# A change to a kernel

A Trainium2 kernel in raw Bass. Each change is traced through the code before it is run; then its result is given, and at the end why.

## The inputs

From the reference program:

~~~python
kernel_name = 'mk_adj_preln_d1_adj_r2_899ddf'
_drawn_inputs = setup_inputs
def setup_inputs(seed: int=0):
    np.random.seed(seed)
    _w = jnp.asarray
    def _rec_inputs():
        import jax
        import jax.numpy as jnp
        _gk = jax.random.key(seed)
        x = 7.22e-05 + 1 * jax.random.normal(jax.random.fold_in(_gk, 1), (4096, 512), jnp.float32)
        _a = jax.random.bernoulli(jax.random.fold_in(_gk, 2), 0.000976562, (4096, 4096))
        _af = _a.astype(jnp.float32)
        adj = _af
        return (x, adj)
    x, adj = _rec_inputs()
    def _L0_gnn_setup():
        import jax, jax.numpy as jnp
        import numpy as np
        N = 4096
        D = 512
        key = jax.random.key(seed)
        ks = jax.random.split(key, 13)
        w_scale = 1.0 / np.sqrt(D)
        inp = {'query': jax.random.normal(ks[0], (N, D), dtype=jnp.float32), 'key': jax.random.normal(ks[1], (N, D), dtype=jnp.float32), 'value': jax.random.normal(ks[2], (N, D), dtype=jnp.float32), 'adj_matrix': jax.random.randint(ks[3], (N, N), 0, 2).astype(jnp.float32), 'Wq': jax.random.normal(ks[4], (D, D), dtype=jnp.float32) * w_scale, 'bq': jax.random.normal(ks[5], (D,), dtype=jnp.float32) * 0.01, 'Wk': jax.random.normal(ks[6], (D, D), dtype=jnp.float32) * w_scale, 'bk': jax.random.normal(ks[7], (D,), dtype=jnp.float32) * 0.01, 'Wv': jax.random.normal(ks[8], (D, D), dtype=jnp.float32) * w_scale, 'bv': jax.random.normal(ks[9], (D,), dtype=jnp.float32) * 0.01, 'Wm': jax.random.normal(ks[10], (D, D), dtype=jnp.float32) * w_scale, 'bm': jax.random.normal(ks[11], (D,), dtype=jnp.float32) * 0.01}
        return inp
    _L0_gnn_all = _L0_gnn_setup()
    _L0_gnn_in = {k: v for k, v in _L0_gnn_all.items() if k in ('key', 'value', 'Wq', 'bq', 'Wk', 'bk', 'Wv', 'bv', 'Wm', 'bm')}
    del _L0_gnn_all
    return {'x': x, 'adj': adj, 'L0_gnn_key': _L0_gnn_in['key'], 'L0_gnn_value': _L0_gnn_in['value'], 'L0_gnn_Wq': _L0_gnn_in['Wq'], 'L0_gnn_bq': _L0_gnn_in['bq'], 'L0_gnn_Wk': _L0_gnn_in['Wk'], 'L0_gnn_bk': _L0_gnn_in['bk'], 'L0_gnn_Wv': _L0_gnn_in['Wv'], 'L0_gnn_bv': _L0_gnn_in['bv'], 'L0_gnn_Wm': _L0_gnn_in['Wm'], 'L0_gnn_bm': _L0_gnn_in['bm']}
def setup_inputs(seed=0):
    import zlib
    import numpy as np
    out = dict(_drawn_inputs(seed))
    spreads = {}
    factors = {'L0_gnn_bq': 45.838, 'L0_gnn_bk': 64.0, 'L0_gnn_bv': 6.794, 'L0_gnn_bm': 6.348}
    for name, (base, spread) in spreads.items():
        noise = np.random.default_rng([zlib.crc32(name.encode()), seed]).standard_normal(out[name].shape)
        drawn = base * np.exp(spread * noise) if base else spread * noise
        out[name] = jnp.asarray(drawn.astype(out[name].dtype))
    for name, factor in factors.items():
        out[name] = (out[name] * factor).astype(out[name].dtype)
    return out
~~~

## The kernel

This version passes the check below. Parts that the changes do not touch are left out, as marked.

~~~python
from contextlib import ExitStack
import concourse.bass as bass
from concourse import mybir
F32 = mybir.dt.float32
BF16 = mybir.dt.bfloat16
U32 = mybir.dt.uint32
I32 = mybir.dt.int32
ALU = mybir.AluOpType
ACT = mybir.ActivationFunctionType
AX = mybir.AxisListType
P = 128
MASKED = -1e9
THRESHOLD = 1e-5
EPS = 1e-5
TOP = 8
SLOTS = TOP
REST = 2 * TOP
FAR = 1000
GROUPS = 4
def graph_attention(nc, x, adj, keyT, valueT, kv, wq, wk, wv, wmT, bq, bk, bv, bm, records, out):
    N, D = x.shape
    T = N // P
    C = D // P
    W = 512
    J = N // W
    G = W // P
    INV = 1.0 / float(N) ** 0.5
    GW = N // GROUPS
    PARTS = 2
    SCAN = 2 * GROUPS + 8
    DOTS = SLOTS + 9
    HALF = SLOTS // 2
    assert N % (2 * P) == 0 and D == W and T > 6 and C * PARTS == 8
    with ExitStack() as ctx:
        def sb(name, shape, dt=F32):
            return ctx.enter_context(nc.sbuf_tensor(name, shape, dt))
        def sem(name):
            return ctx.enter_context(nc.semaphore(name))
# ... lines 39 to 47 left out
        half = sb("half", [P, 1])
# ... lines 49 to 53 left out
        edges = [edges_kv[:, b * SLOTS:(b + 1) * SLOTS, :] for b in range(2)]
# ... lines 55 to 73 left out
        x_bias = [sb(f"x_bias{b}", [P, D]) for b in range(2)]
        out_t = [sb(f"out_t{b}", [P, D]) for b in range(2)]
# ... lines 76 to 95 left out
        record = [sb(f"record{b}", [P, REST + 1], U32) for b in range(2)]
# ... lines 97 to 99 left out
        before = sb("before", [P, P])
# ... lines 101 to 119 left out
        bank = [ctx.enter_context(nc.psum_tensor(f"bank{i}", [P, W], F32)) for i in range(8)]
        p_turn, p_proj, p_shift, p_place, p_ctx, p_out, p_turn_ctx, p_spare = bank
        p_scores_weights = [p_place, p_out, p_turn_ctx, p_spare]
        p_out_weights = [p_out, p_turn_ctx, p_spare, p_ctx]
        weights_in = sem("weights_in")
        late_weights_in = sem("late_weights_in")
# ... lines 126 to 148 left out
        mask_checked = sem("mask_checked")
        columns_made = sem("columns_made")
        used_made = sem("used_made")
        place_summed = sem("place_summed")
        place_made = sem("place_made")
        flagged_made = sem("flagged_made")
        recorded = [sem(f"recorded{b}") for b in range(2)]
        edges_in = [[sem(f"edges_in{b}_{h}") for h in range(2)] for b in range(2)]
        dot_step = sem("dot_step")
        max_made = sem("max_made")
        exp_made = sem("exp_made")
        weights_made = sem("weights_made")
        diag_made = sem("diag_made")
        ctx_summed = sem("ctx_summed")
        ctx_made = sem("ctx_made")
        ctx_turned = sem("ctx_turned")
        ctxT_made = sem("ctxT_made")
        out_summed = sem("out_summed")
        out_read = sem("out_read")
        x_bias_made = sem("x_bias_made")
        out_made = sem("out_made")
        out_stored = [sem(f"out_stored{b}") for b in range(2)]
        rest_listed = sem("rest_listed")
        rest_in = sem("rest_in")
        rest_edges_in = [sem(f"rest_edges_in{h}") for h in range(2)]
        rest_used = sem("rest_used")
        rest_stored = sem("rest_stored")
        verdict_step = sem("verdict_step")
        verdict_summed = sem("verdict_summed")
        verdict_made = sem("verdict_made")
        below = out_t[1]
        d_probs_T = x_t[1], x_bias[1]
        d_names = ("keys_in values_in x_in adj_in x_used adj_used stats_step stats_made rstd_made h_made turned "
                   "turn_read q_summed q_made scores_summed scores_read mask_step max_made exp_made probs_turned "
                   "probs_read ctx_summed ctx_made out_summed out_made out_stored").split()
        d = {name: sem(f"d_{name}") for name in d_names}
        p_scores, p_probs = (p_place, p_out), (p_turn_ctx, p_spare)
        def if_dense(eng):
            eng.wait_ge(verdict_made, 1)
            return eng.If(eng.value_load(verdict_i[0:1, 0:1], min_val=0, max_val=1) < 1)
        def dense_sync(sp):
            with if_dense(sp):
                sp.dma_start(keys_T[:, :, :], keyT.rearrange("(k p) n -> p k n", p=P)).then_inc(d["keys_in"], 16)
                sp.dma_start(values[:, :, :], kv[:, D:2 * D].rearrange("(t p) n -> p t n", p=P)).then_inc(d["values_in"], 16)
                sp.sem_inc(d["out_stored"], 16)
                with sp.Fori(0, T) as t:
                    row = sp.snap(t * P)
                    sp.wait_ge(d["x_used"], t + 1)
                    sp.dma_start(x_t[0][:, :], x[bass.ds(row, P), :]).then_inc(d["x_in"], 16)
                    sp.wait_ge(d["adj_used"], t + 1)
                    sp.dma_start(adj_t[:, :], adj[bass.ds(row, P), :]).then_inc(d["adj_in"], 16)
                    sp.wait_ge(d["out_made"], t + 1)
                    sp.dma_start(out[bass.ds(row, P), :], out_t[0][:, :]).then_inc(d["out_stored"], 16)
                sp.wait_ge(d["out_stored"], 16 * T + 16)
        def dense_gpsimd(pool):
            with if_dense(pool), pool.Fori(0, T) as t:
                pool.wait_ge(d["stats_made"], t + 1)
                nc.gpsimd.tensor_tensor(rstd[:, :], var_eps[:, :], half[:, :], ALU.pow).then_inc(d["rstd_made"], 1)
        def dense_scalar(act):
            def read_turned(to, n):
                act.wait_ge(d["turned"], n)
                nc.scalar.copy(to[:, :, :], p_turn[:, :].rearrange("p (c n) -> p c n", c=C)).then_inc(d["turn_read"], 1)
            with if_dense(act), act.Fori(0, T) as t:
                act.wait_ge(d["stats_made"], t + 1)
                nc.scalar.activation(h_t[:, :], x_t[0][:, :], ACT.Relu, bias=neg_mean[:, :]).then_inc(d["h_made"], 1)
                read_turned(hT, 3 * t + 1)
                read_turned(ctxT, 3 * t + 2)
                for j in range(J):
                    act.wait_ge(d["scores_summed"], J * t + j + 1)
                    nc.scalar.activation(scores[:, j * W:(j + 1) * W], p_scores[j % 2][:, :], ACT.Identity,
                                         bias=shift[:, :], scale=INV).then_inc(d["scores_read"], 1)
                act.wait_ge(d["max_made"], t + 1)
                nc.scalar.activation(scores[:, :], scores[:, :], ACT.Exp, bias=neg_max[:, :],
                                     accum_out=row_sum[:, :]).then_inc(d["exp_made"], 1)
                read_turned(ctxT, 3 * t + 3)
        def dense_vector(dve):
            STATS, MASKS = 3, 4 * J + 1
            with if_dense(dve):
                dve.sem_inc(d["x_used"], 1)
                dve.sem_inc(d["adj_used"], 1)
                with dve.Fori(0, T) as t:
                    alone(dve, (d["x_in"], 16 * t + 16))
                    nc.vector.bn_stats(stats[:, :], x_t[0][:, :]).then_inc(d["stats_step"], 1)
                    alone(dve, (d["stats_step"], STATS * t + 1))
                    nc.vector.bn_aggr(mean_var[:, :], stats[:, :]).then_inc(d["stats_step"], 1)
                    dve.wait_ge(d["stats_step"], STATS * t + 2)
                    nc.vector.tensor_scalar(neg_mean[:, :], mean_var[:, 0:1], -1.0, None, ALU.mult).then_inc(d["stats_step"], 1)
                    nc.vector.tensor_scalar(var_eps[:, :], mean_var[:, 1:2], EPS, None, ALU.add).then_inc(d["stats_made"], 1)
                    dve.wait_ge(d["q_summed"], t + 1)
                    dve.wait_ge(d["rstd_made"], t + 1)
                    nc.vector.scalar_tensor_tensor(q_t[:, :], p_proj[:, :], rstd[:, :], b_scores[:, :],
                                                   ALU.mult, ALU.add).then_inc(d["q_made"], 1)
                    nc.vector.scalar_tensor_tensor(shift[:, :], p_shift[:, 0:1], rstd[:, :], b_shift[:, :],
                                                   ALU.mult, ALU.add).then_inc(d["q_made"], 1)
                    dve.wait_ge(d["adj_in"], 16 * t + 16)
                    for j in range(J):
# ... lines 245 to 253 left out
                        dve.wait_ge(d["mask_step"], n + 3)
                        nc.vector.tensor_tensor(own, own, below[:, :], ALU.add).then_inc(d["mask_step"], 1)
                    dve.wait_ge(d["mask_step"], MASKS * t + 4 * J)
                    nc.vector.tensor_scalar(mean_var[:, 0:1], shift[:, :], 1.0, None, ALU.mult).then_inc(d["adj_used"], 1)
# ... lines 258 to 265 left out
                    dve.wait_ge(d["ctx_made"], 2 * t + 1)
                    dve.wait_ge(d["ctx_summed"], t + 1)
                    nc.vector.tensor_scalar(ctx_t[:, :], p_ctx[:, :], inv_sum[:, :], None, ALU.mult).then_inc(d["ctx_made"], 1)
                    nc.vector.tensor_tensor(x_bias[0][:, :], x_t[0][:, :], b_out[:, :], ALU.add).then_inc(d["x_used"], 1)
                    dve.wait_ge(d["x_used"], t + 2)
                    dve.wait_ge(d["out_summed"], t + 1)
                    dve.wait_ge(d["out_stored"], 16 * t + 16)
                    nc.vector.tensor_tensor(out_t[0][:, :], p_proj[:, :], x_bias[0][:, :], ALU.add).then_inc(d["out_made"], 1)
        def dense_tensor(pe):
            def turn(source, into, count):
                for c in range(C):
                    last = nc.tensor.transpose(into[:, c * P:(c + 1) * P], source[:, c * P:(c + 1) * P], ident[:, :])
                last.then_inc(count, 1)
            with if_dense(pe):
                pe.wait_ge(d["keys_in"], 16)
                pe.wait_ge(d["values_in"], 16)
                with pe.Fori(0, T) as t:
# ... lines 283 to 303 left out
                    for j in range(J):
# ... lines 305 to 309 left out
                        for g in range(G):
                            last = nc.tensor.matmul(p_ctx[:, :], d_probs_T[j % 2][:, g * P:(g + 1) * P],
                                                    values[:, j * G + g, :],
                                                    start=(j == 0 and g == 0), stop=(j == J - 1 and g == G - 1))
                    last.then_inc(d["ctx_summed"], 1)
                    pe.wait_ge(d["ctx_made"], 2 * t + 2)
                    turn(ctx_t, p_turn, d["turned"])
                    pe.wait_ge(d["turn_read"], 3 * t + 3)
                    for c in range(C):
                        last = nc.tensor.matmul(p_proj[:, :], ctxT[:, c, :], w_out[:, c, :], start=(c == 0), stop=(c == C - 1))
                    last.then_inc(d["out_summed"], 1)
        block = ctx.enter_context(nc.Block())
        LAST = T - 1
        PRODUCTS = 2 * C + 4
        def alone(eng, *waits):
            waits = [(semaphore, value if isinstance(value, int) else eng.to_reg(value)) for semaphore, value in waits]
            eng.wait_ge(consts_made, 1)
            for semaphore, value in waits:
                eng.wait_ge(semaphore, value)
        @block.sync
        def _(sp):
            def load_x(t, b):
                sp.dma_start(x_t[b][:, :], x[bass.ts(t, P), :]).then_inc(x_in[b], 16)
            def load_mask(t, b):
                sp.dma_start(mask[b], adj[bass.ts(t, P), :]).then_inc(mask_in[b], 16)
# ... lines 335 to 344 left out
            def load_part(i):
                src = valueT[i // PARTS * P:(i // PARTS + 1) * P, i % PARTS * (N // PARTS):(i % PARTS + 1) * (N // PARTS)]
                sp.dma_start(part[i], src).then_inc(part_in[i], 16)
# ... lines 348 to 353 left out
            def next_mask(t, b):
                sp.wait_ge(mask_scanned, t - 1)
                sp.wait_ge(mask_checked, t - 1)
                load_mask(t, b)
            def next_x(t, b):
                sp.wait_ge(x_bias_made, t - 1)
                sp.wait_ge(h_made, t - 1)
                load_x(t, b)
            def store(t, b):
                sp.wait_ge(out_made, t + 1)
                sp.dma_start(out[bass.ts(t, P), :], out_t[b][:, :]).then_inc(out_stored[b], 16)
            next_mask(2, 0)
            sp.wait_ge(x_kept, 1)
# ... lines 367 to 388 left out
            for b in range(2):
                sp.wait_ge(recorded[b], 16 * (T // 2))
            sp.dma_start(record[0][:, :], records).then_inc(rest_listed, 16)
            store(T - 2, 0)
            store(T - 1, 1)
            for b in range(2):
                sp.wait_ge(out_stored[b], 16 * (T // 2) + 16)
            sp.wait_ge(rest_stored, 16)
            dense_sync(sp)
        @block.gpsimd
        def _(pool):
            for tile, value in ((ident, 0.0), (ones, 1.0), (before, 1.0), (half, -0.5), (expected, 1.0),
                                (flagged, 0.0), (masked[0], MASKED), (masked[1], MASKED)):
                nc.gpsimd.memset(tile[:], value).then_inc(zeros_made, 1)
# ... lines 403 to 405 left out
            nc.gpsimd.iota(blank[:, :], pattern=[[0, REST + 1]], base=N, channel_multiplier=0).then_inc(zeros_made, 1)
            made = 8 + GROUPS + 2
            pool.wait_ge(zeros_made, made)
            nc.gpsimd.memset(expected[:, :, TOP - 1:TOP], 2.0).then_inc(zeros_made, 1)
            nc.gpsimd.affine_select(out=ident[:, :], in_=ident[:, :], compare_op=ALU.not_equal, fill=1.0,
                                    base=0, pattern=[[-1, P]], channel_multiplier=1).then_inc(zeros_made, 1)
            nc.gpsimd.affine_select(out=before[:, :], in_=before[:, :], compare_op=ALU.is_gt, fill=0.0,
                                    base=0, pattern=[[1, P]], channel_multiplier=-1).then_inc(zeros_made, 1)
            pool.wait_ge(zeros_made, made + 3)
            nc.gpsimd.affine_select(out=before[:, :], in_=before[:, :], compare_op=ALU.not_equal, fill=-float(FAR),
                                    base=0, pattern=[[1, P]], channel_multiplier=-1).then_inc(zeros_made, 1)
            pool.wait_ge(zeros_made, made + 4)
            nc.gpsimd.memset(half[:, :], -0.5).then_inc(consts_made, 1)
            nc.gpsimd.memset(edges[0], 0.0).then_inc(zeros_made, 1)
            def make_rstd(t):
                pool.wait_ge(stats_made, t + 1)
                nc.gpsimd.tensor_tensor(rstd[:, :], var_eps[:, :], half[:, :], ALU.pow).then_inc(rstd_made, 1)
            def gather_slot(into, column, arrived):
                nc.gpsimd.indirect_dma_start(
                    out=into, out_offset=None, in_=kv, in_offset=bass.IndirectOffsetOnAxis(ap=column, axis=0),
                    bounds_check=N - 1, oob_is_err=False).then_inc(arrived, 16)
            def gather(t, b, *free):
                alone(pool, (columns_made, t + 1), *free)
                for s in range(SLOTS):
                    gather_slot(edges[b][:, s, :], record[b][:, s:s + 1], edges_in[b][s // HALF])
            def add_bias(t, b):
                if not (isinstance(t, int) and t < 2):
                    pool.wait_ge(out_made, t - 1)
                nc.gpsimd.tensor_tensor(x_bias[b][:, :], x_t[b][:, :], b_out[:, :], ALU.add).then_inc(x_bias_made, 1)
            def finish(t, b):
                pool.wait_ge(out_read, t + 1)
                pool.wait_ge(x_bias_made, t + 1)
                nc.gpsimd.tensor_tensor(out_t[b][:, :], out_t[b][:, :], x_bias[b][:, :], ALU.add).then_inc(out_made, 1)
            def note(t, b):
                alone(pool, (place_made, t + 1))
                nc.gpsimd.indirect_dma_start(
                    out=records, out_offset=bass.IndirectOffsetOnAxis(ap=place_of[b][:, :], axis=0),
                    in_=record[b][:, :], in_offset=None,
                    bounds_check=P - 1, oob_is_err=False).then_inc(recorded[b], 16)
            def keep_x(t):
                pool.wait_ge(h_made, t + 1)
                nc.gpsimd.tensor_copy(x_bias[t][:, :], x_t[t][:, :]).then_inc(x_kept, 1)
            make_rstd(0)
            keep_x(0)
            pool.wait_ge(zeros_made, made + 5)
            gather(0, 0)
            pool.wait_ge(blank_in, 16)
            note(0, 0)
            pool.wait_ge(q_made, 2)
            make_rstd(1)
            keep_x(1)
            pool.wait_ge(parts_summed, 4)
            gather(1, 1)
            note(1, 1)
            pool.wait_ge(late_weights_in, 48)
            pool.wait_ge(products_read, 2 * C + 3)
            nc.gpsimd.tensor_tensor(b_out[:, :], b_out[:, :], bm_wide, ALU.add).then_inc(bias_done, 1)
            pool.wait_ge(bias_done, 1)
            pool.wait_ge(x_kept, 2)
            for t in range(2):
                nc.gpsimd.tensor_tensor(x_bias[t][:, :], x_bias[t][:, :], b_out[:, :], ALU.add).then_inc(x_bias_made, 1)
            make_rstd(2)
            gather(2, 0, (ctx_summed, 1))
            note(2, 0)
            def step(u, b):
                t = 2 * u + b
                finish(t - 2, b)
                make_rstd(t + 1)
                add_bias(t, b)
                gather(t + 1, 1 - b, (ctx_summed, t))
                note(t + 1, 1 - b)
            with pool.Fori(1, T // 2 - 1) as u:
                step(u, 0)
                step(u, 1)
            step(T // 2 - 1, 0)
            finish(LAST - 2, 1)
            add_bias(LAST, 1)
            pool.wait_ge(rest_listed, 16)
            pool.wait_ge(h_made, LAST)
            nc.gpsimd.indirect_dma_start(
                out=x_t[0][:, :], out_offset=None, in_=x,
                in_offset=bass.IndirectOffsetOnAxis(ap=record[0][:, REST:REST + 1], axis=0),
                bounds_check=N - 1, oob_is_err=False).then_inc(rest_in, 16)
            pool.wait_ge(mask_scanned, T)
            pool.wait_ge(mask_checked, T)
            for s in range(SLOTS, REST):
                gather_slot(rest_edges[1][:, s - SLOTS, :], record[0][:, s:s + 1], rest_edges_in[1])
            pool.wait_ge(ctx_summed, LAST)
            for s in range(SLOTS):
                gather_slot(rest_edges[0][:, s, :], record[0][:, s:s + 1], rest_edges_in[0])
            finish(LAST - 1, 0)
            make_rstd(T)
            pool.wait_ge(rest_in, 16)
            add_bias(T, 0)
            finish(LAST, 1)
            finish(T, 0)
            pool.wait_ge(out_made, T + 1)
            for b in range(2):
                pool.wait_ge(out_stored[b], 16 * (T // 2) + 16)
            nc.gpsimd.indirect_dma_start(
                out=out, out_offset=bass.IndirectOffsetOnAxis(ap=record[0][:, REST:REST + 1], axis=0),
                in_=out_t[0][:, :], in_offset=None,
                bounds_check=N - 1, oob_is_err=False).then_inc(rest_stored, 16)
            pool.wait_ge(rest_stored, 16)
            dense_gpsimd(pool)
        @block.scalar
        def _(act):
            def make_h(t, b):
                act.wait_ge(stats_made, t + 1)
                nc.scalar.activation(h_t[:, :], x_t[b][:, :], ACT.Relu, bias=neg_mean[:, :]).then_inc(h_made, 1)
            def turn_h(t):
                act.wait_ge(h_turned, t + 1)
                nc.scalar.copy(hT[:, :, :], p_turn[:, :].rearrange("p (c n) -> p c n", c=C)).then_inc(hT_made, 1)
            def check_mask(u, b):
                act.wait_ge(mask_in[b], 16 * u + 16)
                nc.scalar.activation(junk, mask[b], ACT.Relu, scale=-1.0,
                                     accum_out=negatives[:, bass.ds(2 * u + b, 1)]).then_inc(mask_checked, 1)
            def read_ctx(t):
                act.wait_ge(ctx_turned, t + 1)
                nc.scalar.copy(ctxT[:, :, :], p_turn_ctx[:, :].rearrange("p (c n) -> p c n", c=C)).then_inc(ctxT_made, 1)
            def exponentials(t, masked_t, e):
                act.wait_ge(max_made, t + 1)
                nc.scalar.activation(e[:, :], masked_t[:, :], ACT.Exp, bias=neg_max[:, :]).then_inc(exp_made, 1)
            def diagonals(t, slots):
                act.wait_ge(weights_made, t + 1)
                if not (isinstance(t, int) and t == 0):
                    act.wait_ge(ctx_summed, t)
                for s in range(slots):
                    ins = nc.scalar.activation(diag[:, s, :], ident[:, :], ACT.Copy, scale=weight[:, s:s + 1])
                    if (s + 1) % (slots // 2) == 0:
                        ins.then_inc(diag_made, 1)
            def sum_part(i):
                act.wait_ge(part_in[i], 16)
                act.wait_ge(mask_checked, 2 if i < 6 else 3)
                if i >= 2:
                    act.wait_ge(parts_summed, i - 1)
                nc.scalar.activation(junk[:, i % 2 * (N // PARTS):(i % 2 + 1) * (N // PARTS)], part[i], ACT.Identity,
                                     accum_out=part_sums[:, i // PARTS, i % PARTS:i % PARTS + 1]).then_inc(parts_summed, 1)
            def read_product(into, c, banks, before):
                act.wait_ge(products, before + c + 1)
                nc.scalar.copy(into[:, c, :], banks[c][:, :]).then_inc(products_read, 1)
            act.wait_ge(consts_made, 1)
            act.wait_ge(weights_in, 16 * 5)
            wide = [out_t[0], out_t[1]]
            for i, b in enumerate((0, 2)):
                for c in range(C):
                    nc.scalar.activation(wide[i][:, c * P:(c + 1) * P], ones[:, :], ACT.Copy,
                                         scale=bias_cols[:, b, c:c + 1]).then_inc(wide_made, 1)
            make_h(0, 0)
            read_product(w_scores, 0, p_scores_weights, 0)
            check_mask(0, 0)
# ... lines 557 to 566 left out
            turn_h(1)
            def read_out(t, u, b):
                act.wait_ge(out_summed, t + 1)
                act.wait_ge(out_stored[b], 16 * u + 16)
                nc.scalar.copy(out_t[b][:, :], p_out[:, :]).then_inc(out_read, 1)
            for i in range(1, 4):
                sum_part(i)
# ... lines 574 to 595 left out
            exponentials(1, masked[0], e_t[0])
            def step(u, b):
                t = 2 * u + b
                diagonals(t - 1, SLOTS)
                read_out(t - 2, u - 1, b)
                check_mask(u + b, 1 - b)
                make_h(t + 1, 1 - b)
                turn_h(t + 1)
                read_ctx(t - 1)
                exponentials(t, masked[0], e_t[0])
            with act.Fori(1, T // 2 - 1) as u:
                step(u, 0)
                step(u, 1)
            step(T // 2 - 1, 0)
            diagonals(LAST - 1, SLOTS)
            read_out(LAST - 2, T // 2 - 2, 1)
            read_ctx(LAST - 1)
            exponentials(LAST, masked[0], e_t[0])
            make_h(T, 0)
            turn_h(T)
            diagonals(LAST, SLOTS)
            read_out(LAST - 1, T // 2 - 1, 0)
            read_ctx(LAST)
            read_out(LAST, T // 2 - 1, 1)
            exponentials(T, masked[1], e_t[1])
            diagonals(T, REST)
            read_ctx(T)
            read_out(T, T // 2, 0)
            dense_scalar(act)
        @block.vector
        def _(dve):
            def row_stats(t, b, *loaded):
                alone(dve, *loaded)
                nc.vector.bn_stats(stats[:, :], x_t[b][:, :]).then_inc(stats_step, 1)
            def mean_and_var(t):
                alone(dve, (stats_step, 3 * t + 1))
                nc.vector.bn_aggr(mean_var[:, :], stats[:, :]).then_inc(stats_step, 1)
            def mean_out(t):
                dve.wait_ge(stats_step, 3 * t + 2)
                if not (isinstance(t, int) and t == 0):
                    dve.wait_ge(h_made, t)
                    dve.wait_ge(rstd_made, t)
                nc.vector.tensor_scalar(neg_mean[:, :], mean_var[:, 0:1], -1.0, None, ALU.mult).then_inc(stats_step, 1)
            def var_out(t):
                nc.vector.tensor_scalar(var_eps[:, :], mean_var[:, 1:2], EPS, None, ALU.add).then_inc(stats_made, 1)
            def find_largest(b, g):
                nc.vector.max(cand[:, g, :], mask[b][:, g * GW:(g + 1) * GW]).then_inc(scan_step, 1)
            def find_columns(t, b):
                alone(dve, (scan_step, SCAN * t + GROUPS))
                for g in range(GROUPS):
                    ins = nc.vector.max_index(where[:, g, :], cand[:, g, :], mask[b][:, g * GW:(g + 1) * GW])
                    ins.then_inc(scan_step if g < GROUPS - 1 else mask_scanned, 1)
            def make_keys(t):
                dve.wait_ge(mask_scanned, t + 1)
                nc.vector.tensor_tensor(key_of[:, :, :], group_top[:, :, :], where[:, :, :], ALU.subtract).then_inc(scan_step, 1)
                nc.vector.tensor_tensor(is_expected[:, :, :], cand[:, :, :], expected[:, :, :], ALU.is_equal).then_inc(scan_step, 1)
            def keep_edges(t):
                n = SCAN * t + 2 * GROUPS - 1
                dve.wait_ge(scan_step, n + 1)
                nc.vector.scalar_tensor_tensor(edge_key[:, :, :], cand[:, :, :], 0.0, key_of[:, :, :],
                                               ALU.is_gt, ALU.mult).then_inc(scan_step, 1)
                dve.wait_ge(scan_step, n + 2)
                nc.vector.tensor_tensor(odd_all[:, bass.ds(t, 1), :].rearrange("p a n -> p (a n)"),
                                        is_expected[:, :, :].rearrange("p g n -> p (g n)"),
                                        cand[:, :, :].rearrange("p g n -> p (g n)"), ALU.not_equal).then_inc(scan_step, 1)
            def first_top(t):
                alone(dve, (scan_step, SCAN * t + 2 * GROUPS + 2))
                nc.vector.max(top_key[:, 0:TOP], edge_key[:, :, :]).then_inc(scan_step, 1)
            def drop_top(t):
                alone(dve, (scan_step, SCAN * t + 2 * GROUPS + 4))
                nc.vector.match_replace(later_key[:, :, :], top_key[:, 0:TOP], edge_key[:, :, :], 0.0).then_inc(scan_step, 1)
            def second_top(t):
                alone(dve, (scan_step, SCAN * t + 2 * GROUPS + 5))
                nc.vector.max(top_key[:, TOP:REST], later_key[:, :, :]).then_inc(scan_step, 1)
            def make_record(t, u, b):
                dve.wait_ge(scan_step, SCAN * t + 2 * GROUPS + 6)
                if not (isinstance(u, int) and u == 0):
                    dve.wait_ge(recorded[b], 16 * u)
                nc.vector.tensor_scalar(record[b][:, 0:REST], top_key[:, :], -1.0, float(N), ALU.mult, ALU.add).then_inc(columns_made, 1)
                nc.vector.tensor_scalar(used[b][:, :], top_key[:, :], 0.0, None, ALU.is_gt).then_inc(used_made, 1)
                nc.vector.tensor_copy(record[b][:, REST:REST + 1], row_numbers[:, bass.ds(t, 1)]).then_inc(scan_step, 1)
                nc.vector.scalar_tensor_tensor(more_all[:, bass.ds(t, 1), :].rearrange("p a n -> p (a n)"),
                                               edge_key[:, :, :].rearrange("p g n -> p (g n)"), top_key[:, REST - 1:REST],
                                               edge_key[:, :, :].rearrange("p g n -> p (g n)"),
                                               ALU.is_lt, ALU.mult).then_inc(scan_step, 1)
            def make_place(t, b):
                dve.wait_ge(place_summed, t + 1)
                nc.vector.tensor_scalar(place_of[b][:, :], p_place[:, 0:1], float(FAR), None, ALU.add).then_inc(place_made, 1)
            def count_flagged(b):
                nc.vector.tensor_tensor(flagged[:, :], flagged[:, :], used[b][:, SLOTS:SLOTS + 1], ALU.add).then_inc(flagged_made, 1)
            def read_q(t):
                dve.wait_ge(q_summed, t + 1)
                dve.wait_ge(rstd_made, t + 1)
                nc.vector.scalar_tensor_tensor(q_t[:, :], p_proj[:, :], rstd[:, :], b_scores[:, :],
                                               ALU.mult, ALU.add).then_inc(q_made, 1)
            def read_shift():
                nc.vector.scalar_tensor_tensor(shift[:, :], p_shift[:, 0:1], rstd[:, :], b_shift[:, :],
                                               ALU.mult, ALU.add).then_inc(q_made, 1)
            def dot(t, i, s, key_rows):
                if i == 0:
                    dve.wait_ge(q_made, 2 * t + 2)
                if i >= 2:
                    dve.wait_ge(dot_step, DOTS * t + i - 1)
                nc.vector.tensor_tensor_reduce(out=product[i % 2], in0=key_rows, in1=q_t[:, :],
                                               scale=INV, scalar=0.0, op0=ALU.mult, op1=ALU.add,
                                               accum_out=dots[:, s:s + 1]).then_inc(dot_step, 1)
            def add_shift(t, used_t, slots):
                dve.wait_ge(dot_step, DOTS * t + slots)
                nc.vector.scalar_tensor_tensor(scaled[:, 0:slots], dots[:, 0:slots], shift[:, :], used_t[:, 0:slots],
                                               ALU.add, ALU.mult).then_inc(dot_step, 1)
            def below_threshold(t, slots):
                dve.wait_ge(dot_step, DOTS * t + slots + 1)
                nc.vector.tensor_scalar(low[:, 0:slots], scaled[:, 0:slots], THRESHOLD, MASKED, ALU.is_lt, ALU.mult).then_inc(dot_step, 1)
            def above_minus_threshold(t, slots):
                dve.wait_ge(dot_step, DOTS * t + slots + 2)
                nc.vector.scalar_tensor_tensor(low[:, 0:slots], scaled[:, 0:slots], -THRESHOLD, low[:, 0:slots],
                                               ALU.is_gt, ALU.mult).then_inc(dot_step, 1)
            def mask_low(t, masked_t, slots):
                dve.wait_ge(dot_step, DOTS * t + slots + 3)
                nc.vector.tensor_tensor(masked_t[:, 0:slots], scaled[:, 0:slots], low[:, 0:slots], ALU.add).then_inc(dot_step, 1)
            def maximum(t, masked_t, slots):
                dve.wait_ge(dot_step, DOTS * t + slots + 4)
                nc.vector.reduce_max(row_max[:, :], masked_t[:, :], AX.X).then_inc(dot_step, 1)
            def maximum_out(t, slots):
                dve.wait_ge(dot_step, DOTS * t + slots + 5)
                nc.vector.tensor_scalar(neg_max[:, :], row_max[:, :], -1.0, None, ALU.mult).then_inc(max_made, 1)
            def subtract_w0(t, e, slots):
                dve.wait_ge(exp_made, t + 1)
                nc.vector.tensor_scalar(above_w0[:, 0:slots], e[:, 0:slots], e[:, slots:slots + 1], 0.0,
                                        ALU.subtract, ALU.add, accum_out=weight_sum[:, :]).then_inc(dot_step, 1)
            def sum_row(t, e, slots):
                dve.wait_ge(dot_step, DOTS * t + slots + 6)
                nc.vector.scalar_tensor_tensor(row_sum[:, :], e[:, slots:slots + 1], float(N), weight_sum[:, :],
                                               ALU.mult, ALU.add).then_inc(dot_step, 1)
            def invert_sum(t, slots):
                dve.wait_ge(dot_step, DOTS * t + slots + 7)
                nc.vector.reciprocal(inv_sum[:, :], row_sum[:, :]).then_inc(dot_step, 1)
            def make_weights(t, e, slots):
                dve.wait_ge(dot_step, DOTS * t + slots + 8)
                nc.vector.tensor_tensor(w0[:, :], e[:, slots:slots + 1], inv_sum[:, :], ALU.mult).then_inc(dot_step, 1)
                nc.vector.tensor_scalar(weight[:, 0:slots], above_w0[:, 0:slots], inv_sum[:, :], None, ALU.mult).then_inc(weights_made, 1)
            def read_ctx(t):
                dve.wait_ge(ctx_summed, t + 1)
                nc.vector.scalar_tensor_tensor(ctx_t[:, :], value_sum, w0[:, :], p_ctx[:, :],
                                               ALU.mult, ALU.add).then_inc(ctx_made, 1)
            dve.wait_ge(consts_made, 1)
            row_stats(0, 0, (x_in[0], 16))
# ... lines 743 to 773 left out
            for s in range(SLOTS):
                if s % HALF == 0:
                    dve.wait_ge(edges_in[0][s // HALF], 16 * HALF)
                dot(0, s, s, edges[0][:, s, 0:D])
            add_shift(0, used[0], SLOTS)
# ... lines 779 to 786 left out
            maximum_out(0, SLOTS)
            def step(u, b):
                t = 2 * u + b
                un, bn = (u + 1, 0) if b else (u, 1)
                key_rows = [edges[b][:, s, 0:D] for s in range(SLOTS)]
                row_stats(t + 1, bn, (x_in[bn], 16 * un + 16), (mask_in[bn], 16 * un + 16))
                find_largest(bn, 0)
                subtract_w0(t - 1, e_t[0], SLOTS)
                mean_and_var(t + 1)
                sum_row(t - 1, e_t[0], SLOTS)
                mean_out(t + 1)
                invert_sum(t - 1, SLOTS)
                var_out(t + 1)
                make_weights(t - 1, e_t[0], SLOTS)
                for g in range(1, GROUPS):
                    find_largest(bn, g)
                find_columns(t + 1, bn)
                make_keys(t + 1)
                dve.wait_ge(edges_in[b][0], 16 * HALF * u + 16 * HALF)
                dot(t, 0, 0, key_rows[0])
                keep_edges(t + 1)
                dot(t, 1, 1, key_rows[1])
                first_top(t + 1)
                dot(t, 2, 2, key_rows[2])
                drop_top(t + 1)
                dot(t, 3, 3, key_rows[3])
                second_top(t + 1)
                make_record(t + 1, un, bn)
                if isinstance(t, int) and t == 1:
                    dve.wait_ge(products_read, PRODUCTS)
                read_ctx(t - 1)
                dve.wait_ge(edges_in[b][1], 16 * HALF * u + 16 * HALF)
                for s in range(HALF, SLOTS):
                    dot(t, s, s, key_rows[s])
                add_shift(t, used[b], SLOTS)
                read_q(t + 1)
                below_threshold(t, SLOTS)
                read_shift()
                above_minus_threshold(t, SLOTS)
                make_place(t + 1, bn)
                mask_low(t, masked[0], SLOTS)
                count_flagged(bn)
                maximum(t, masked[0], SLOTS)
                maximum_out(t, SLOTS)
            step(0, 1)
            with dve.Fori(1, T // 2 - 1) as u:
                step(u, 0)
                step(u, 1)
            step(T // 2 - 1, 0)
            def weights(t, e, slots):
                subtract_w0(t, e, slots)
                sum_row(t, e, slots)
                invert_sum(t, slots)
                make_weights(t, e, slots)
            def end_scores(t, used_t, masked_t, slots):
                add_shift(t, used_t, slots)
                below_threshold(t, slots)
                above_minus_threshold(t, slots)
                mask_low(t, masked_t, slots)
                maximum(t, masked_t, slots)
                maximum_out(t, slots)
            weights(LAST - 1, e_t[0], SLOTS)
            for s in range(SLOTS):
                if s % HALF == 0:
                    dve.wait_ge(edges_in[1][s // HALF], 16 * HALF * (T // 2))
                dot(LAST, s, s, edges[1][:, s, 0:D])
            read_ctx(LAST - 1)
            end_scores(LAST, used[1], masked[0], SLOTS)
            row_stats(T, 0, (rest_in, 16))
            mean_and_var(T)
            mean_out(T)
            var_out(T)
            nc.vector.tensor_scalar(used[0][:, :], record[0][:, 0:REST], float(N), None, ALU.is_lt).then_inc(rest_used, 1)
            weights(LAST, e_t[0], SLOTS)
            read_q(T)
            read_shift()
            dve.wait_ge(rest_edges_in[1], 16 * (REST - SLOTS))
            for i, s in enumerate(range(SLOTS, REST)):
                dot(T, i, s, rest_edges[1][:, s - SLOTS, 0:D])
            read_ctx(LAST)
            dve.wait_ge(rest_edges_in[0], 16 * SLOTS)
            for s in range(SLOTS):
                dot(T, REST - SLOTS + s, s, rest_edges[0][:, s, 0:D])
            dve.wait_ge(rest_used, 1)
            end_scores(T, used[0], masked[1], REST)
            weights(T, e_t[1], REST)
            nc.vector.reduce_sum(verdict[:, 0:1], odd_all, AX.XY).then_inc(verdict_step, 1)
            nc.vector.reduce_sum(verdict[:, 1:2], more_all, AX.XY).then_inc(verdict_step, 1)
            dve.wait_ge(mask_checked, T)
            nc.vector.reduce_sum(verdict[:, 2:3], negatives[:, :], AX.X).then_inc(verdict_step, 1)
            dve.wait_ge(verdict_step, 3)
            nc.vector.reduce_sum(verdict[:, 3:4], verdict[:, 0:3], AX.X).then_inc(verdict_step, 1)
            dve.wait_ge(verdict_step, 4)
            nc.vector.tensor_scalar(verdict[:, 4:5], verdict[:, 3:4], 0.0, None, ALU.is_equal).then_inc(verdict_step, 1)
            read_ctx(T)
            dve.wait_ge(verdict_summed, 1)
            nc.vector.tensor_scalar(verdict[:, 5:6], p_place[:, 1:2], float(P), None, ALU.is_equal).then_inc(verdict_step, 1)
            nc.vector.tensor_scalar(verdict[:, 6:7], p_place[:, 2:3], float(P), None, ALU.is_le).then_inc(verdict_step, 1)
            dve.wait_ge(verdict_step, 7)
            nc.vector.tensor_tensor(verdict_i[:, :], verdict[:, 5:6], verdict[:, 6:7], ALU.mult).then_inc(verdict_made, 1)
            dense_vector(dve)
        @block.tensor
        def _(pe):
            def project_q(t):
                pe.wait_ge(h_made, t + 1)
                for c in range(C):
                    last = nc.tensor.transpose(p_turn[:, c * P:(c + 1) * P], h_t[:, c * P:(c + 1) * P], ident[:, :])
                last.then_inc(h_turned, 1)
                pe.wait_ge(hT_made, t + 1)
                if not (isinstance(t, int) and t == 0):
                    pe.wait_ge(q_made, 2 * t)
                for c in range(C):
                    nc.tensor.matmul(p_proj[:, :], hT[:, c, :], w_scores[:, c, :], start=(c == 0), stop=(c == C - 1))
                for c in range(C):
                    last = nc.tensor.matmul(p_shift[:, 0:1], hT[:, c, :], w_shift[:, c:c + 1],
                                            start=(c == 0), stop=(c == C - 1))
                last.then_inc(q_summed, 1)
            def place(t, b, first=False):
                pe.wait_ge(used_made, t + 1)
                if not first:
                    pe.wait_ge(flagged_made, t)
                nc.tensor.matmul(p_place[:, 0:1], before[:, :], used[b][:, SLOTS:SLOTS + 1], start=True, stop=False)
                nc.tensor.matmul(p_place[:, 0:1], ones[:, :], flagged[:, :], start=False, stop=True).then_inc(place_summed, 1)
            def project_out(t):
                pe.wait_ge(ctx_made, t + 1)
                for c in range(C):
                    last = nc.tensor.transpose(p_turn_ctx[:, c * P:(c + 1) * P], ctx_t[:, c * P:(c + 1) * P], ident[:, :])
                last.then_inc(ctx_turned, 1)
                pe.wait_ge(ctxT_made, t + 1)
                if not (isinstance(t, int) and t == 0):
                    pe.wait_ge(out_read, t)
                for c in range(C):
                    last = nc.tensor.matmul(p_out[:, :], ctxT[:, c, :], w_out[:, c, :], start=(c == 0), stop=(c == C - 1))
                last.then_inc(out_summed, 1)
            def weigh(t, value_rows):
                half = len(value_rows) // 2
                for s, rows in enumerate(value_rows):
                    if s % half == 0:
                        pe.wait_ge(diag_made, 2 * t + s // half + 1)
                    last = nc.tensor.matmul(p_ctx[:, :], diag[:, s, :], rows, start=(s == 0), stop=(s == len(value_rows) - 1))
                last.then_inc(ctx_summed, 1)
            value_rows = [[edges[b][:, s, D:2 * D] for s in range(SLOTS)] for b in range(2)]
            rest_rows = [rest_edges[s // SLOTS][:, s % SLOTS, D:2 * D] for s in range(REST)]
            def product_of(left, right, into):
                for c in range(C):
                    for k in range(C):
                        last = nc.tensor.matmul(into[c][:, :], raw[left][:, k, c * P:(c + 1) * P],
                                                raw[right][:, k, :], start=(k == 0), stop=(k == C - 1))
                    last.then_inc(products, 1)
            pe.wait_ge(weights_in, 16 * 5)
            product_of("wq", "wk", p_scores_weights)
            pe.wait_ge(wide_made, 2 * C)
            wide = [out_t[0], out_t[1]]
            for k in range(C):
                nc.tensor.matmul(p_ctx[:, :], wide[0][:, k * P:(k + 1) * P], raw["wk"][:, k, :],
                                 start=(k == 0), stop=(k == C - 1))
            for c in range(C):
                for k in range(C):
                    nc.tensor.matmul(p_shift[:, c:c + 1], raw["wq"][:, k, c * P:(c + 1) * P],
                                     bias_cols[:, 1, k:k + 1], start=(k == 0), stop=(k == C - 1))
# ... lines 947 to 962 left out
            pe.wait_ge(products_read, 2 * C + 2)
            weigh(0, value_rows[0])
            project_q(2)
            pe.wait_ge(parts_spread, 1)
# ... lines 967 to 973 left out
            project_out(0)
            def step(t, b):
                weigh(t - 1, value_rows[1 - b])
                project_q(t + 1)
                place(t + 1, 1 - b)
                project_out(t - 1)
            with pe.Fori(2, LAST - 1, 2) as t:
                step(t, 0)
                step(t + 1, 1)
            step(LAST - 1, 0)
            weigh(LAST - 1, value_rows[0])
            project_out(LAST - 1)
# ... lines 986 to 994 left out
def kernel(**inputs):
# ... lines 996 to 998 left out
    def down(b):
        return np.ascontiguousarray(b.reshape(-1, P).T)
# ... lines 1001 to 1009 left out
    for name, a in laid.items():
        a = np.ascontiguousarray(a)
        arrays[f"in_{name}"] = a
        args[name] = nc.dram_tensor(f"in_{name}", a.shape, mybir.dt.from_np(a.dtype), kind="ExternalInput").ap()
    args["records"] = nc.dram_tensor("records", (P, REST + 1), U32, kind="Internal").ap()
    args["out"] = nc.dram_tensor("out_0", g["x"].shape, F32, kind="ExternalOutput").ap()
# ... lines 1016 to 1019 left out
~~~

## The check

Each version is built for the chip and then run in the instruction-level simulator with its race detector on. The run must end, and the outputs must be finite and agree with the reference within bounds. A version can fail by a data race, a semaphore race, a deadlock, NaN or inf, wrong values, a read of memory that it has not written, or a refusal by the build. The simulator fills memory that was never written with NaN and refuses most reads of bytes that still belong to an earlier tile.

## Change 1, to the kernel above

~~~diff
--- before.py
+++ after.py
@@ -172,6 +172,7 @@
         rest_in = sem("rest_in")
         rest_edges_in = [sem(f"rest_edges_in{h}") for h in range(2)]
         rest_used = sem("rest_used")
+        rest_made = sem("rest_made")
         rest_stored = sem("rest_stored")
         verdict_step = sem("verdict_step")
         verdict_summed = sem("verdict_summed")
@@ -424,10 +425,13 @@
                 nc.gpsimd.indirect_dma_start(
                     out=into, out_offset=None, in_=kv, in_offset=bass.IndirectOffsetOnAxis(ap=column, axis=0),
                     bounds_check=N - 1, oob_is_err=False).then_inc(arrived, 16)
+            def gather_half(b, h):
+                for s in range(h * HALF, (h + 1) * HALF):
+                    gather_slot(edges[b][:, s, :], record[b][:, s:s + 1], edges_in[b][h])
             def gather(t, b, *free):
                 alone(pool, (columns_made, t + 1), *free)
-                for s in range(SLOTS):
-                    gather_slot(edges[b][:, s, :], record[b][:, s:s + 1], edges_in[b][s // HALF])
+                for h in range(2):
+                    gather_half(b, h)
             def add_bias(t, b):
                 if not (isinstance(t, int) and t < 2):
                     pool.wait_ge(out_made, t - 1)
@@ -477,7 +481,14 @@
             with pool.Fori(1, T // 2 - 1) as u:
                 step(u, 0)
                 step(u, 1)
-            step(T // 2 - 1, 0)
+            finish(LAST - 3, 0)
+            make_rstd(LAST)
+            add_bias(LAST - 1, 0)
+            alone(pool, (columns_made, T), (ctx_summed, LAST - 1))
+            gather_half(1, 0)
+            note(LAST, 1)
+            alone(pool)
+            gather_half(1, 1)
             finish(LAST - 2, 1)
             add_bias(LAST, 1)
             pool.wait_ge(rest_listed, 16)
@@ -490,16 +501,15 @@
             pool.wait_ge(mask_checked, T)
             for s in range(SLOTS, REST):
                 gather_slot(rest_edges[1][:, s - SLOTS, :], record[0][:, s:s + 1], rest_edges_in[1])
+            make_rstd(T)
             pool.wait_ge(ctx_summed, LAST)
             for s in range(SLOTS):
                 gather_slot(rest_edges[0][:, s, :], record[0][:, s:s + 1], rest_edges_in[0])
             finish(LAST - 1, 0)
-            make_rstd(T)
             pool.wait_ge(rest_in, 16)
             add_bias(T, 0)
             finish(LAST, 1)
-            finish(T, 0)
-            pool.wait_ge(out_made, T + 1)
+            pool.wait_ge(rest_made, 1)
             for b in range(2):
                 pool.wait_ge(out_stored[b], 16 * (T // 2) + 16)
             nc.gpsimd.indirect_dma_start(
@@ -532,7 +542,7 @@
                     act.wait_ge(ctx_summed, t)
                 for s in range(slots):
                     ins = nc.scalar.activation(diag[:, s, :], ident[:, :], ACT.Copy, scale=weight[:, s:s + 1])
-                    if (s + 1) % (slots // 2) == 0:
+                    if (s + 1) % HALF == 0:
                         ins.then_inc(diag_made, 1)
             def sum_part(i):
                 act.wait_ge(part_in[i], 16)
@@ -620,7 +630,6 @@
             exponentials(T, masked[1], e_t[1])
             diagonals(T, REST)
             read_ctx(T)
-            read_out(T, T // 2, 0)
             dense_scalar(act)
         @block.vector
         def _(dve):
@@ -879,6 +888,10 @@
             dve.wait_ge(verdict_step, 4)
             nc.vector.tensor_scalar(verdict[:, 4:5], verdict[:, 3:4], 0.0, None, ALU.is_equal).then_inc(verdict_step, 1)
             read_ctx(T)
+            dve.wait_ge(out_summed, T + 1)
+            dve.wait_ge(x_bias_made, T + 1)
+            dve.wait_ge(out_stored[0], 16 * (T // 2) + 16)
+            nc.vector.tensor_tensor(out_t[0][:, :], p_out[:, :], x_bias[0][:, :], ALU.add).then_inc(rest_made, 1)
             dve.wait_ge(verdict_summed, 1)
             nc.vector.tensor_scalar(verdict[:, 5:6], p_place[:, 1:2], float(P), None, ALU.is_equal).then_inc(verdict_step, 1)
             nc.vector.tensor_scalar(verdict[:, 6:7], p_place[:, 2:3], float(P), None, ALU.is_le).then_inc(verdict_step, 1)
@@ -919,10 +932,9 @@
                     last = nc.tensor.matmul(p_out[:, :], ctxT[:, c, :], w_out[:, c, :], start=(c == 0), stop=(c == C - 1))
                 last.then_inc(out_summed, 1)
             def weigh(t, value_rows):
-                half = len(value_rows) // 2
                 for s, rows in enumerate(value_rows):
-                    if s % half == 0:
-                        pe.wait_ge(diag_made, 2 * t + s // half + 1)
+                    if s % HALF == 0:
+                        pe.wait_ge(diag_made, 2 * t + s // HALF + 1)
                     last = nc.tensor.matmul(p_ctx[:, :], diag[:, s, :], rows, start=(s == 0), stop=(s == len(value_rows) - 1))
                 last.then_inc(ctx_summed, 1)
             value_rows = [[edges[b][:, s, D:2 * D] for s in range(SLOTS)] for b in range(2)]
~~~

### Trace

1. The diff, hunk by hunk.
 - New semaphore `rest_made`.
 - `gather` is split into `gather_half(b, h)`, touching `edges[b]`, `record[b]` and `edges_in[b][h]`.
 - Pool's `step(T // 2 - 1, 0)` is written out, with `note(LAST, 1)` between the two halves.
 - `make_rstd(T)` moves ahead of `ctx_summed >= LAST`. `finish(T, 0)` and its `out_made` wait go, and a `rest_made` wait comes in.
 - `diagonals` increments `diag_made` every HALF slots.
 - Scalar loses `read_out(T, T // 2, 0)`.
 - Vector gains three waits and `out_t[0] = p_out + x_bias[0]`, which increments `rest_made`.
 - `weigh` waits on `diag_made` every HALF slots and drops its local `half`.

2. Numbers: N = 4096, T = 32, LAST = 31, SLOTS = 8, HALF = 4, REST = 16. `gather_half(b, 0)` covers s = 0..3 and `gather_half(b, 1)` covers s = 4..7. The old code used `edges_in[b][s // HALF]`, the same semaphores in the same order. Every looped `gather` is therefore unchanged.

3. Pool's last step. The old t was 30, giving `finish(28, 0)`, `make_rstd(31)`, `add_bias(30, 0)`, `gather(31, 1, (ctx_summed, 30))`, `note(31, 1)`. The new lines are `finish(LAST - 3, 0)` = 28, `make_rstd(LAST)` = 31, `add_bias(LAST - 1, 0)` = 30, and `alone` with `columns_made` 32 and `ctx_summed` 30. All values agree.

4. Does `note` ahead of the second half close a cycle? `note(31, 1)` waits `place_made >= 32`. Vector's `make_place(31)` sits in `step(15, 0)`, before any dot of t = 31, and that step needs only `edges_in[0]`, filled by gather(30). PE's `place(31, 1)` sits in `step(LAST - 1, 0)` after `weigh(29)` and `project_q(31)`. The latter needs h of 31, whose statistics Vector makes early in the same step. `flagged_made >= 31` comes from counts made earlier. Nothing there needs slots 4..7 of t = 31, so no cycle.

5. Are the buffers of the second half free? `edges[1]` slots 4..7 were last read by the dots of t = 29 and by `weigh(29)`. `ctx_summed >= 30` covers the matmuls. `columns_made >= 32` comes from `make_record(31)`, later on Vector than those dots. Both waits precede the second half on Pool's queue, so `alone(pool)` with no pairs loses nothing. `record[1]` is only read by `note`, and no `make_record` follows for b = 1. The sync load goes into `record[0]`. Vector waits `edges_in[1][1] >= 16 * 4 * 16` = 1024, and 16 gathers of four DMAs give 1024.

6. `make_rstd(T)` moved up. It waits `stats_made >= 33`, from `var_out(32)`. Is rstd still being read? `read_q(31)` and `read_shift()` come in Vector's `step(15, 0)`. `dot(LAST, 0, ...)` waits `q_made >= 64` before `row_stats(T)`, so both reads are complete before `stats_made` reaches 33.

7. Can that wait stall what Vector needs? Before `var_out(32)`, Vector needs `exp_made` 31, `edges_in[1]`, `ctx_summed` 31, `rest_in` 16, `h_made` 32 and `rstd_made` 32. Pool has already issued the gathers for `edges_in[1]` and `rest_in`, and `make_rstd(31)` gives the last. Scalar reaches `h_made` 32 in `step(15, 0)`. Its `read_out(28, 14, 0)` needs a store whose `finish` Pool ran earlier. `ctx_summed` 31 was already a Vector condition in `read_ctx(LAST - 1)`. The delayed `rest_edges[0]` gather is waited on by Vector only after `read_q(T)`, which the moved `make_rstd` serves. No cycle.

8. `diag_made`. For 8 slots, `slots // 2` = 4 = HALF, so nothing changes. After t = 31 the count is 64. For T with 16 slots, `(s + 1) % HALF == 0` increments after s = 3, 7, 11, 15: 65, 66, 67, 68. `weigh(32)` waits at s = 0, 4, 8, 12 for 65, 66, 67, 68. Each wait covers the four diagonals it reads. `last` remains the 16th matmul. The closure name `half` for Pool's pow operand is the SBUF tensor and is untouched by removing the local.

9. The waits removed with `read_out(T)` are `out_summed >= 33` and `out_stored[0] >= 272`; with `finish(T, 0)`, `out_read >= 33` and `x_bias_made >= 33`. Vector now has `out_summed, T + 1`, `x_bias_made, T + 1` and `out_stored[0], 16 * (T // 2) + 16`. The first two are 33 and the last is 272. Only the `out_read` handshake disappears, because one instruction does both halves.

10. Can `x_bias_made` reach 33? Two initial increments, thirty from `add_bias(2)` to `add_bias(31)`, one from `add_bias(T, 0)`: 33. That last one waits `out_made >= 31`, given by `finish(30, 0)` just before it. `out_stored[0]` at 272 needs `store(T - 2, 0)`, which waits the same `out_made` 31 and the earlier `recorded` counts. `note(31, 1)` comes well before. None of this waits on the new Vector instruction.

11. Can `out_summed` reach 33? `project_out(32)` needs `ctx_made` 33 from `read_ctx(T)`, placed immediately before the new waits, then `ctxT_made` 33 from Scalar's retained `read_ctx(T)`, and `out_read >= 32` from `read_out(LAST, ...)`. All exist. PE's ending at lines 986 to 994 is left out. The printed Vector code reaches verdict step 5 before `read_ctx(T)`, so PE may place its verdict matmul on either side of `project_out(T)` without blocking. Whether an unseen line waits `out_read` or `out_made` at 33 cannot be read here. The printed stores stop at 32.

12. Operands and races of the new instruction. The inputs are one PSUM tensor and one SBUF tensor, fp32, [128, 512], within the one-PSUM-input limit the Trainium skill states for VectorE in "PSUM — Partial Sum Buffer". Does another engine touch bank `p_out`? Scalar's last read, of t = 31, is ordered before PE's write by `out_read >= 32`, and PE's write is ordered by `out_summed`. Scalar no longer reads it outside the dense path. `out_t[0]` was last written by `finish(30, 0)` and read by the store, closed by 272. Pool's scatter waits `rest_made` and both `out_stored` counts, so it reads the new tile and does not overtake the row stores.

13. The dense path. PE could next write `p_out` only after `verdict_made`, from a Vector instruction issued later. Same-queue completion on Vector is strict FIFO, and that instruction also follows `verdict_step >= 7`, whose last two increments come after the new one. Sync enters dense after `rest_stored`, which now follows `rest_made`. Scalar enters earlier but blocks on `verdict_made`. In `dense_vector` the write of `x_bias[0]` follows Vector's own wait for `verdict_step >= 7`, and `out_t[0]` is written there only behind dense work fed by Sync.

14. Value check: the old result was copy of p_out plus x_bias, and the new result is the same fp32 sum. Rows whose record index is N are dropped by `bounds_check=N - 1` as before. `rest_made` has one increment and one wait.

15. Weighing: every moved wait has its counterpart and no count is short. The riskiest access is the new read of `p_out` and `x_bias[0]` into `out_t[0]`, closed by the waits at 33, 33 and 272 and by Pool's `pool.wait_ge(rest_made, 1)`. What remains is an unseen PE line that might want the removed `out_read` increment. The forecast is a pass.

Verdict before the run: it passes the check (chance of passing: 90 in 100).

### Result

The version passed the check.

## Why change 1 passed

A near version failed with a semaphore race:

~~~text
SemaphoreRace: DVE (I-1782) increments semaphore 158:out_made from 32 to 33 and is not ordered after SP (I-186)'s wait for it >= 32, which can be met by Pool (I-582) (incremented it to 32) and also by this update: on hardware the wait may pass after either.
~~~

From that version to this one:

~~~diff
--- before.py
+++ after.py
@@ -173,4 +173,5 @@
         rest_edges_in = [sem(f"rest_edges_in{h}") for h in range(2)]
         rest_used = sem("rest_used")
+        rest_made = sem("rest_made")
         rest_stored = sem("rest_stored")
         verdict_step = sem("verdict_step")
@@ -509,5 +510,5 @@
             add_bias(T, 0)
             finish(LAST, 1)
-            pool.wait_ge(out_made, T + 1)
+            pool.wait_ge(rest_made, 1)
             for b in range(2):
                 pool.wait_ge(out_stored[b], 16 * (T // 2) + 16)
@@ -891,5 +892,5 @@
             dve.wait_ge(x_bias_made, T + 1)
             dve.wait_ge(out_stored[0], 16 * (T // 2) + 16)
-            nc.vector.tensor_tensor(out_t[0][:, :], p_out[:, :], x_bias[0][:, :], ALU.add).then_inc(out_made, 1)
+            nc.vector.tensor_tensor(out_t[0][:, :], p_out[:, :], x_bias[0][:, :], ALU.add).then_inc(rest_made, 1)
             dve.wait_ge(verdict_summed, 1)
             nc.vector.tensor_scalar(verdict[:, 5:6], p_place[:, 1:2], float(P), None, ALU.is_equal).then_inc(verdict_step, 1)
~~~

The riskiest point is the merged last add, moved from Pool to Vector. Its completion signal must not count towards `out_made` unless it is ordered after Pool's 32nd increment. Sync's `store(T - 1, 1)` waits `out_made` at 32, meant for Pool's `finish(LAST, 1)`.

The near version signalled the Vector add with `.then_inc(out_made, 1)`. Its message names Vector's increment from 32 to 33 as not ordered after Sync's wait for 32, which either engine could meet. The printed waits agree. The Vector add needs `out_summed` 33, `x_bias_made` 33 and `out_stored[0]` 272. `add_bias(T, 0)` gives the bias count before `finish(LAST, 1)` on Pool, and the 272 ends with `store(T - 2, 0)`. None of the three waits needs `finish(LAST, 1)` or Sync's wait. If Vector came first, Sync could store `out_t[1]` without its bias (not run).

Here the add ends in `.then_inc(rest_made, 1)` and Pool waits `pool.wait_ge(rest_made, 1)`. All printed main-path `out_made` increments stay on Pool, 32 in all. In the earlier kernel the 33rd came from Pool too, in `finish(T, 0)`, issued after the 32nd. The rule comes from the message: a later increment that can also meet a wait must be ordered after it or after the increments that the wait counted.

On a chip. No chip run of this version is shown, and a pass in the simulator leaves that open.

The trace in hindsight. Step 14 decided it, with "`rest_made` has one increment and one wait". It did not say that sharing `out_made` would race, so the central risk was closed only in passing.

Step 9 is false in "Only the `out_read` handshake disappears": Pool's 33rd `out_made` increment and `pool.wait_ge(out_made, T + 1)` go too, with `rest_made` in their place.

Step 13 says "Same-queue completion on Vector is strict FIFO"; the Trainium skill gives a strict FIFO queue. The wait for `verdict_step` at 7 supplies completion order too: its last two increments come from Vector instructions issued after the new add.

Step 11 rested partly on left-out PE lines; the pass settles that no unseen wait there hung the run.

To carry over. When a final update moves to another engine, check whether its increment could meet an earlier threshold wait on a shared semaphore before the intended engine's increment; data waits on the update need not order it after that wait.
